# Steady-state attention pipeline: earlier scores and late-key products on TensorE, re-planned PSUM bank table, matching VectorE state update order

A Trainium2 kernel in raw Bass, reviewed for correctness before it was run.

## The reference

~~~python
import numpy as np
import jax
import jax.numpy as jnp
def _softmax(x, axis=-1):
    return jax.nn.softmax(x, axis=axis)
def _gelu(x):
    return jax.nn.gelu(x, approximate=True)
def _silu(x):
    return jax.nn.silu(x)
def _sigmoid(x):
    return jax.nn.sigmoid(x)
def _layernorm(x, axis=-1, eps=1e-05):
    m = jnp.mean(x, axis=axis, keepdims=True)
    v = jnp.var(x, axis=axis, keepdims=True)
    return (x - m) / jnp.sqrt(v + eps)
def _scatter_add(tgt, idx, src, axis=0):
    return tgt.at[idx].add(src)
def _segment_sum(src, seg, n):
    return jax.ops.segment_sum(src, seg, n)
kernel_name = 'mk_seq_preln_d1_jaxref_r4_5ae320'
def setup_inputs(seed: int=0):
    np.random.seed(seed)
    _w = jnp.asarray
    def _L0_attn_setup():
        import jax, jax.numpy as jnp
        import numpy as np
        B, N, DIM, H, DH = (1, 512, 256, 16, 64)
        EPS = 0.001
        def _split_heads(t):
            b, n, _ = t.shape
            return t.reshape(b, n, H, DH).transpose(0, 2, 1, 3)
        key = jax.random.key(seed)
        ks = jax.random.split(key, 6)
        x = jax.random.normal(ks[0], (B, N, DIM), dtype=jnp.float32)
        scale = 1.0 / np.sqrt(DIM)
        Wq = jax.random.normal(ks[1], (DIM, H * DH), dtype=jnp.float32) * scale
        Wk = jax.random.normal(ks[2], (DIM, H * DH), dtype=jnp.float32) * scale
        Wv = jax.random.normal(ks[3], (DIM, H * DH), dtype=jnp.float32) * scale
        Wo = jax.random.normal(ks[4], (H * DH, DIM), dtype=jnp.float32) * (1.0 / np.sqrt(H * DH))
        bo = jax.random.normal(ks[5], (DIM,), dtype=jnp.float32) * 0.01
        return {'x': x, 'Wq': Wq, 'Wk': Wk, 'Wv': Wv, 'Wo': Wo, 'bo': bo}
    _L0_attn_in = _L0_attn_setup()
    def _L0_ffn_setup():
        import jax, jax.numpy as jnp
        import numpy as np
        BLOCK = 16
        _GRID = jnp.array([0.0, 0.5, 1.0, 1.5, 2.0, 3.0, 4.0, 6.0], dtype=jnp.float32)
        _MID = jnp.array([0.25, 0.75, 1.25, 1.75, 2.5, 3.5, 5.0], dtype=jnp.float32)
        def fp4_quant_dequant(x):
            shape = x.shape
            xb = x.reshape(shape[:-1] + (shape[-1] // BLOCK, BLOCK))
            scale = jnp.max(jnp.abs(xb), axis=-1, keepdims=True) / 6.0
            scale = jnp.maximum(scale, jnp.float32(1e-12))
            xn = xb / scale
            idx = jnp.searchsorted(_MID, jnp.abs(xn))
            q = _GRID[idx] * jnp.sign(xn) * scale
            return q.reshape(shape)
        def fp4_linear(x, w):
            xq = fp4_quant_dequant(x)
            wq = fp4_quant_dequant(w)
            return jnp.einsum('bsk,nk->bsn', xq, wq)
        key = jax.random.key(seed)
        k1, k2, k3, k4 = jax.random.split(key, 4)
        H, I = (256, 704)
        x = jax.random.normal(k1, (4, 1024, H), dtype=jnp.float32)
        w_gate = jax.random.normal(k2, (I, H), dtype=jnp.float32) * 0.02
        w_up = jax.random.normal(k3, (I, H), dtype=jnp.float32) * 0.02
        w_down = jax.random.normal(k4, (H, I), dtype=jnp.float32) * 0.02
        return {'x': x, 'w_gate': w_gate, 'w_up': w_up, 'w_down': w_down}
    _L0_ffn_in = _L0_ffn_setup()
    _d = {'L0_attn_x': _L0_attn_in['x'], 'L0_attn_Wq': _L0_attn_in['Wq'], 'L0_attn_Wk': _L0_attn_in['Wk'], 'L0_attn_Wv': _L0_attn_in['Wv'], 'L0_attn_Wo': _L0_attn_in['Wo'], 'L0_attn_bo': _L0_attn_in['bo'], 'L0_ffn_w_gate': _L0_ffn_in['w_gate'], 'L0_ffn_w_up': _L0_ffn_in['w_up'], 'L0_ffn_w_down': _L0_ffn_in['w_down']}
    _x0 = _d['L0_attn_x']
    _d['L0_attn_x'] = jax.random.normal(jax.random.fold_in(jax.random.key(seed), 1), (16, 512, 256), dtype=_x0.dtype)
    del _x0
    return _d
def reference(L0_attn_x, L0_attn_Wq, L0_attn_Wk, L0_attn_Wv, L0_attn_Wo, L0_attn_bo, L0_ffn_w_gate, L0_ffn_w_up, L0_ffn_w_down):
    def _L0_attn_ref(x, Wq, Wk, Wv, Wo, bo):
        import jax, jax.numpy as jnp
        import numpy as np
        B, N, DIM, H, DH = (1, 512, 256, 16, 64)
        EPS = 0.001
        def _split_heads(t):
            b, n, _ = t.shape
            return t.reshape(b, n, H, DH).transpose(0, 2, 1, 3)
        b, n, _ = x.shape
        q = _split_heads(x @ Wq)
        k = _split_heads(x @ Wk)
        v = _split_heads(x @ Wv)
        q = jax.nn.relu(q) + EPS
        k = jax.nn.relu(k) + EPS
        k_cumsum = jnp.cumsum(k, axis=2)
        context = jnp.cumsum(jnp.einsum('bhnd,bhne->bhnde', k, v), axis=2)
        D_inv = 1.0 / jnp.einsum('bhnd,bhnd->bhn', k_cumsum, q)
        attn = jnp.einsum('bhnd,bhnde,bhn->bhne', q, context, D_inv)
        attn = attn.transpose(0, 2, 1, 3).reshape(b, n, H * DH)
        return attn @ Wo + bo
    def _L0_ffn_ref(x, w_gate, w_up, w_down):
        import jax, jax.numpy as jnp
        import numpy as np
        BLOCK = 16
        _GRID = jnp.array([0.0, 0.5, 1.0, 1.5, 2.0, 3.0, 4.0, 6.0], dtype=jnp.float32)
        _MID = jnp.array([0.25, 0.75, 1.25, 1.75, 2.5, 3.5, 5.0], dtype=jnp.float32)
        def fp4_quant_dequant(x):
            shape = x.shape
            xb = x.reshape(shape[:-1] + (shape[-1] // BLOCK, BLOCK))
            scale = jnp.max(jnp.abs(xb), axis=-1, keepdims=True) / 6.0
            scale = jnp.maximum(scale, jnp.float32(1e-12))
            xn = xb / scale
            idx = jnp.searchsorted(_MID, jnp.abs(xn))
            q = _GRID[idx] * jnp.sign(xn) * scale
            return q.reshape(shape)
        def fp4_linear(x, w):
            xq = fp4_quant_dequant(x)
            wq = fp4_quant_dequant(w)
            return jnp.einsum('bsk,nk->bsn', xq, wq)
        gate = fp4_linear(x, w_gate)
        y = fp4_linear(x, w_up)
        h = jax.nn.silu(gate) * y
        return fp4_linear(h, w_down)
    x = L0_attn_x
    x = x + _L0_attn_ref(_layernorm(x, axis=-1), L0_attn_Wq, L0_attn_Wk, L0_attn_Wv, L0_attn_Wo, L0_attn_bo)
    x = x + _L0_ffn_ref(_layernorm(x, axis=-1), L0_ffn_w_gate, L0_ffn_w_up, L0_ffn_w_down)
    return x
_drawn_inputs = setup_inputs
def setup_inputs(seed=0):
    import zlib
    import numpy as np
    out = dict(_drawn_inputs(seed))
    spreads = {}
    factors = {'L0_attn_bo': 5.269}
    for name, (base, spread) in spreads.items():
        noise = np.random.default_rng([zlib.crc32(name.encode()), seed]).standard_normal(out[name].shape)
        drawn = base * np.exp(spread * noise) if base else spread * noise
        out[name] = jnp.asarray(drawn.astype(out[name].dtype))
    for name, factor in factors.items():
        out[name] = (out[name] * factor).astype(out[name].dtype)
    return out
~~~

## The kernel before

This version passed the check below.

Parts that the change does not touch are left out, as marked.

~~~python
from contextlib import ExitStack
import concourse.bass as bass
from concourse import mybir
ALU = mybir.AluOpType
ACT = mybir.ActivationFunctionType
AX = mybir.AxisListType
F32 = mybir.dt.float32
F32R = mybir.dt.float32r
I32 = mybir.dt.int32
BF16 = mybir.dt.bfloat16
P = 128
HALF = 2
FP4_BLOCK = 16
QK_EPS = 0.001
LN_EPS = 1e-5
SCALE_FLOOR = 1e-12
SQUARE_SCALE = 2.0 ** 11 / 6.0 ** 0.5
SQUARE_SHIFT = 341.0 * 2.0 ** 14
TIE_DOWN = 1.0 - 2.0 ** -22
class Banks:
    def __init__(self, table):
        self.table = table
# ... lines 23 to 36 left out
def build_program(nc, x, Wq, Wk, Wv, Wo, bo, w_gate, w_up, w_down, out):
    SEQS, N, DIM = x.shape
    INNER = Wq.shape[1]
    FFN = w_gate.shape[0]
    DH = 64
    HEADS = INNER // DH
    PAIRS = HEADS // 2
    CHUNKS = N // P
    UNITS = CHUNKS // HALF
    ALL_CHUNKS = SEQS * CHUNKS
    ALL_HALVES = SEQS * UNITS
    KD = DIM // P
    KI = INNER // P
    KF = -(-FFN // P)
    FPAD = KF * P
    FH = FFN // 2
    VW = DH + 1
    XB, HB = DIM // FP4_BLOCK, FFN // FP4_BLOCK
    PAD_BLOCKS = (FPAD - FFN) // FP4_BLOCK
    HALF_PAIRS = PAIRS // 2
    HALF_COLS = HALF_PAIRS * VW
    HQ_GROUPS = [(0, 4), (4, KF)]
    LAST_HQ_GROUPS = [(0, 2), (2, KF)]
    END = ALL_CHUNKS - 2
    LAST = ALL_CHUNKS - 1
    GROUP = 32
    GROUPS = P // GROUP
    SENT_HQ = range(1, END - 3)
    SENT_ATTN = range(CHUNKS, END)
    WARM = CHUNKS
    LATE_HQ = range(1, END - 4, 2)
# ... lines 68 to 70 left out
    with ExitStack() as ctx:
        def sb(name, shape, dt=F32):
            return ctx.enter_context(nc.sbuf_tensor(name, shape, dt))
        def sem(name):
            return ctx.enter_context(nc.semaphore(name))
# ... lines 76 to 105 left out
        attn_away = nc.dram_tensor("attn_away", (P, INNER), F32, kind="Internal").ap()
# ... lines 107 to 124 left out
        hq_away = nc.dram_tensor("hq_away", (P, FPAD), F32, kind="Internal").ap()
        hqT_hi, hqT_lo = sb("hqT_hi", [P, KF, P], F32R), sb("hqT_lo", [P, KF, P], F32R)
        out_sb = sb("out_sb", [P, 2, DIM])
        banks_all = ctx.enter_context(nc.psum_tensor("bank", [P, 8, 512], F32))
# ... lines 129 to 161 left out
        x_amax_ready, x_scale_ready, x_inv_ready, x_scaled_ready = (
            sem("x_amax_ready"), sem("x_scale_ready"), sem("x_inv_ready"), sem("x_scaled_ready"))
        x_square_ready, x_round, x_grid_ready, xq_ready = (
            sem("x_square_ready"), sem("x_round"), sem("x_grid_ready"), sem("xq_ready"))
        xq_turned, xqT_hi_ready, xqT_ready = sem("xq_turned"), sem("xqT_hi_ready"), sem("xqT_ready")
        gate_done, up_done = sem("gate_done"), sem("up_done")
        silu_ready, hid_ready = sem("silu_ready"), sem("hid_ready")
        h_amax_ready, h_scale_ready, h_inv_ready, h_scaled_ready = (
            sem("h_amax_ready"), sem("h_scale_ready"), sem("h_inv_ready"), sem("h_scaled_ready"))
        h_square_ready, h_round, h_grid_ready, hq_ready = (
            sem("h_square_ready"), sem("h_round"), sem("h_grid_ready"), sem("hq_ready"))
        hq_turned, hqT_hi_ready, hqT_ready = sem("hq_turned"), sem("hqT_hi_ready"), sem("hqT_ready")
        attn_copied, hq_copied = sem("attn_copied"), sem("hq_copied")
        attn_blocks_ready, attn_sent, attn_back = (
            sem("attn_blocks_ready"), sem("attn_sent"), sem("attn_back"))
        down_done, out_ready = sem("down_done"), sem("out_ready")
        hq_blocks_ready, hq_sent, hq_back = sem("hq_blocks_ready"), sem("hq_sent"), sem("hq_back")
        out_stored = sems("out_stored", 2)
        def place(g):
            if g < WARM:
                return f"warm{g}"
            return g % CHUNKS if g < END else g - END + CHUNKS
        def unit_place(u, t):
            return place(HALF * (u - 1) + t) if u else "first"
        def hq_groups(n):
            return LAST_HQ_GROUPS if n == LAST else HQ_GROUPS
        def side_by_side(name, g, n):
            k = bank_of[name, place(g), n]
            assert bank_of[name, place(g), n + 1] == k + 1
            return banks_all[:, k:k + 2, 0:HALF_COLS]
        def exists(n, count):
            return 0 <= n < count
        def run_steps(step, even_step=None, odd_step=None):
            for g in range(END):
                (step if g < WARM or not even_step else odd_step if g % 2 else even_step)(*divmod(g, CHUNKS))
        QK_ORDER = [0, 4, 2, 6, 1, 5, 3, 7]
        FIRST_QK_ORDER = [0, 2, 4, 6, 1, 3, 5, 7]
        def qk_tile(u, n):
            return (QK_ORDER if u else FIRST_QK_ORDER)[n]
        first = [("x", "first", 0)] + [("v", "first", n) for n in range(2 * HALF)]
        first += [("qk", "first", n) for n in range(PAIRS)]
        warm = {
            "x": [(0,), (), (4,), ()],
            "scores": [(1, 2), (5, 6), (5, 6), (2, 3, 4, 5)],
            "k": [(3, 4), (7, 0), (7, 0), ()],
            "xq": [(5,), (1,), (1,), (6,)],
            "v": [(6, 7), (2, 3), (2, 3), (7, 0)],
            "kv": [(0, 1), (4, 5), (4, 5), ()],
            "av": [(2, 3, 4, 5), (6, 7, 0, 1), (6, 7, 0, 1), (1, 2, 3, 4)],
            "wo": [(2,), (2,), (5,), (6,)],
            "gate_up": [(7, 0, 1, 2), (0, 1, 2, 3), (3, 4, 5, 6), (3, 4, 5, 6)],
            "late_kv": [(), (3, 4), (2, 3), (0, 1)],
            "qk": [(), (3, 4, 5, 6, 4, 5, 6, 7), (), (6, 7, 0, 1, 7, 0, 1, 2)],
            "down": [(7,), (0,), (2,), (3,)],
        }
        steady = {
            "x": [(0,), (), (7,), ()],
            "scores": [(5, 3), (3, 6), (6, 2), (2, 5, 7, 3)],
            "k": [(1, 6), (4, 7), (0, 1), ()],
            "xq": [(4,), (4,), (5,), (0,)],
            "v": [(2, 7), (5, 0), (7, 3), (6, 0)],
            "kv": [(0, 1), (3, 4), (4, 5), ()],
            "av": [(3, 4, 5, 6), (6, 7, 1, 2), (6, 7, 0, 1), (1, 2, 4, 5)],
            "gate_up": [(7, 4, 5, 0), (7, 3, 5, 2), (5, 3, 6, 4), (4, 5, 3, 7)],
            "late_kv": [(), (1, 2), (3, 4), (0, 1)],
            "qk": [(), (5, 0, 5, 6, 4, 6, 0, 1), (), (7, 3, 7, 1, 6, 1, 2, 4)],
            "wo": [(3,), (2,), (6,), (2,)],
            "down": [(1,), (5,), (2,), (7,)],
        }
        end = {
            "late_kv": [(0, 1), (6, 7)],
            "scores": [(4, 2), (4, 5, 7, 6)],
            "k": [(3, 5)],
            "xq": [(6,), (0,), (2,), (5,)],
            "kv": [(0, 1)],
            "av": [(4, 5, 2, 3), (2, 3, 5, 6)],
            "attn": [(3, 2), (6, 4)],
            "wo": [(1,), (3,)],
            "hq": [(6, 1), (7, 1), (3, 0), (2, 1), (2, 1)],
            "gate_up": [(7, 6, 1, 7), (1, 0, 7, 2), (4, 2, 6, 5), (3, 4, 5, 0)],
            "down": [(4,), (1,), (6,), (3,), (3,)],
        }
        end_banks = {(name, CHUNKS + k, n): at for name, steps in end.items()
                     for k, places in enumerate(steps) for n, at in enumerate(places)}
        steady_banks = {(name, c, n): at for name, steps in steady.items()
                        for c, places in enumerate(steps) for n, at in enumerate(places)}
        warm_banks = {(name, f"warm{g}", n): at for name, steps in warm.items()
                      for g, places in enumerate(steps) for n, at in enumerate(places)}
        bank_of = {**in_turn(first, 8), **warm_banks, **steady_banks, **end_banks}
        bank_of.update({(name, f"warm{g}", n): bank_of["av", f"warm{g}", n] for name in ("attn", "hq")
                        for g in range(WARM) for n in range(2)})
        def key_rows(pair, late):
            at = DH * ((pair >= PAIRS // 2) != late)
            return slice(at, at + DH)
        def query_rows(pair, late):
            at = DH * ((pair % 2 == 1) != late)
            return slice(at, at + DH)
        def probs_cols(pair, odd, late):
            at = 512 * odd + (2 * (pair % (PAIRS // 2)) + late) * DH
            return slice(at, at + DH)
        def early_cols(pair):
            at = pair % 2 * 3 * DH
            return slice(at, at + DH)
        def late_cols(pair):
            at = pair % 2 * 3 * DH + (1 + pair // (PAIRS // 2)) * DH
            return slice(at, at + DH)
        probs_tiles = [probs[:, 6 * DH * n:6 * DH * (n + 1)] for n in range(4)]
        last_probs_tiles = [t[:].rearrange("p h d -> p (h d)")[:, 0:6 * DH]
                            for t in (x_in[0], x_in[1], xn, x_bias[0])]
        state_mid = probs[:, 1024:1024 + PAIRS * VW].rearrange("p (n e) -> p n e", e=VW)
        def key_order(pair):
            return slice(DH, 3 * DH) if pair >= PAIRS // 2 else slice(0, P)
        def key_cols(t, pair, late):
            at = t * P + DH * ((pair >= PAIRS // 2) != late)
            return slice(at, at + DH)
        ffn_jobs = [(which, j, 2 * DIM) for which in ("gate", "up") for j in range(KF // 2)]
        GATE_UP_JOBS = len(ffn_jobs)
        ffn_jobs += [("down", r, FFN) for r in range(KD)]
        JOBS_AT = {(0, "begin"): (0,), (0, "attend"): (1,), (1, "scores"): (2,), (1, "attend"): (3,),
                   (1, "project"): (4,), (1, "out"): (5,), (2, "out"): (6,), (3, "project"): (7,)}
        def jobs_at(g, place):
            return JOBS_AT.get((g, place), ())
        def first_turn_of(job):
            return job if job < GATE_UP_JOBS else GATE_UP_JOBS + (job - GATE_UP_JOBS) * len(HQ_GROUPS)
        w_scales = [h_scale[:], w_scale[:, 0, :], w_scale[:, 1, :], w_scale[:, 2, :]]
        w_stage = [hid[:], h_scaled[:], silu[:].rearrange("p h f -> p (h f)")]
        W_BANKS = [("xq", "warm0", 0), ("gate_up", "warm0", 0), ("xq", "warm1", 0), ("hq", "warm1", 0), ("hq", "warm1", 0), ("hq", "warm1", 0),
                   ("hq", "warm2", 0), ("gate_up", "warm2", 0), ("hq", "warm3", 1), ("hq", "warm3", 0)]
        def ffn_turns(job):
            which, j, _ = job
# ... lines 292 to 312 left out
        POOL_HQ = range(END - 3, END)
        POOL_ATTN = (END,)
# ... lines 315 to 456 left out
        def _(pe):
# ... lines 458 to 492 left out
            def project_v(b, c, u, t):
                for n in range(2):
# ... lines 495 to 503 left out
                    product(dst, lambda kt: xT_lo[:, kt, t, at], lambda kt: wv_hi[:, kt, cols], KD, last=True
                            ).then_inc(v_projected, 1)
            def project_qk(b, c, u, n0, n1):
                pe.wait_ge(xT_ready, 2 * u + 2)
                for n in range(n0, n1):
                    k = banks.take(pe, ("qk", unit_place(u, 1), n), b, qk_relu,
                                   lambda b, n=n: PAIRS * (UNITS * b + c // 2 + 1) + n + 1 if c != "first" else n + 1)
                    for s in range(2):
# ... lines 512 to 518 left out
                    last.then_inc(qk_projected, 1)
            def scores(b, c, g, u):
                t = c % 2
                pe.wait_ge(qk_ready, PAIRS * u + 4)
                to = [banks.take(pe, ("scores", place(g), odd), b, probs_ready,
                                 lambda b, odd=odd: 4 * (CHUNKS * b + c) + 2 * odd + 2) for odd in range(2)]
                for j in range(HALF_PAIRS):
# ... lines 526 to 536 left out
                last.then_inc(scores_done, 4)
            def last_scores(b, c, g, u, parts=range(2)):
                t = c % 2
                for n in parts:
                    pe.wait_ge(qk_ready, PAIRS * u + 4 * (n + 1))
                    to = [banks.take(pe, ("scores", place(g), 2 * n + odd), b, probs_ready,
                                        lambda b, m=2 * n + odd: 4 * (CHUNKS * b + c) + m + 1) for odd in range(2)]
                    for j in (2 * n, 2 * n + 1):
# ... lines 545 to 568 left out
            def keys_by_values(c, kv, late):
# ... lines 570 to 578 left out
                return last
            def late_keys(b, c, g):
                kv = [banks.take(pe, ("late_kv", place(g), n), b, state_ready, lambda b: (CHUNKS - 1) * b + c)
                      for n in range(2)]
                keys_by_values(c - 1, kv, True).then_inc(kv_done, 1)
            def attend(b, c, g, u, between):
# ... lines 585 to 591 left out
                early_keys()
                to = [[banks.take(pe, ("av", place(g), 2 * half + odd), b, attn_ready,
                                  lambda b, half=half: 2 * (CHUNKS * b + c) + half + 1) for odd in range(2)]
                      for half in range(2)]
# ... lines 596 to 604 left out
                for first in (True, False):
                    for half in range(2):
                        if not first:
                            pe.wait_ge(late_keys_done, 2 * ((CHUNKS - 1) * b + c) + half + 1)
                        for pair in range(HALF_PAIRS * half, HALF_PAIRS * (half + 1)):
# ... lines 610 to 613 left out
                for late in (False, True):
                    if not late and c == 0:
                        continue
                    if late:
# ... lines 618 to 631 left out
            def last_attend(b, c, g, u):
# ... lines 633 to 635 left out
                tiles = last_probs_tiles if g == LAST else probs_tiles
                to = [[banks.take(pe, ("av", place(g), 2 * half + odd), b, attn_ready,
                                  lambda b, half=half: 2 * (CHUNKS * b + c) + half + 1) for odd in range(2)]
                      for half in range(2)]
# ... lines 640 to 681 left out
            def project_out(b, c, g):
                k = banks.take(pe, ("wo", place(g), 0), b, x2_ready, lambda b: CHUNKS * b + c + 1)
                dst = bank[k][:, 0:DIM]
                pe.wait_ge(attnT_hi_ready, 2 * (g + 1))
# ... lines 686 to 690 left out
            def turn_xq(b, c, g):
# ... lines 692 to 695 left out
                last.then_inc(xq_turned, 1)
            def gate_up(b, c, g, half):
                cols = slice(half * FH, (half + 1) * FH)
                pe.wait_ge(xqT_hi_ready, g + 1)
                for s, (w_hi, w_lo, done, used) in enumerate(((wg_hi, wg_lo, gate_done, silu_ready),
                                                              (wu_hi, wu_lo, up_done, hid_ready))):
                    k = banks.take(pe, ("gate_up", place(g + 2), 2 * half + s), b, used,
                                   lambda b: 2 * (CHUNKS * b + c - 2) + half + 1)
                    dst = bank[k][:, 0:FH]
                    product(dst, lambda kt: xqT_hi[:, kt, :], lambda kt: w_hi[:, kt, cols], KD, first=True)
                    product(dst, lambda kt: xqT_hi[:, kt, :], lambda kt: w_lo[:, kt, cols], KD)
                    pe.wait_ge(xqT_ready, g + 1)
                    product(dst, lambda kt: xqT_lo[:, kt, :], lambda kt: w_hi[:, kt, cols], KD, last=True
                            ).then_inc(done, 1)
            def turn_hq(b, c, g, n):
                pe.wait_ge(hq_ready, g + 1 + n * (g == LAST))
                if g in POOL_HQ:
                    k = banks.take(pe, ("hq", place(g + 3), n), b, hq_copied,
                                   lambda b: 2 * (CHUNKS * b + c - 3 - POOL_HQ[0]) + n + 1)
                else:
                    k = banks.take(pe, ("hq", place(g + 3), n), b, hqT_ready,
                                   lambda b: 2 * (CHUNKS * b + c - 3) + n + 1)
                k0, k1 = hq_groups(g)[n]
                for kt in range(k0, k1):
                    last = pe.transpose(turn[k][:, kt - k0, :], hq[:, kt * P:(kt + 1) * P], ident[:])
                last.then_inc(hq_turned, 1)
            def down(b, c, g, between=None):
                k = banks.take(pe, ("down", place(g + 3), 0), b, out_ready, lambda b: CHUNKS * b + c - 2)
                dst = bank[k][:, 0:DIM]
                pe.wait_ge(hqT_hi_ready, 2 * (g + 1))
                high, rest = hqT_of(g)
                product(dst, lambda kt: high[:, kt, :], lambda kt: wd_hi[:, kt, :], KF, first=True)
                product(dst, lambda kt: high[:, kt, :], lambda kt: wd_lo[:, kt, :], KF - 1)
                if between:
                    between()
                pe.wait_ge(hqT_ready, 2 * (g + 1))
                product(dst, lambda kt: rest[:, kt, :], lambda kt: wd_hi[:, kt, :], KF, last=True
                        ).then_inc(down_done, 1)
            def idle_products(n, cols):
                for _ in range(n):
                    pe.matmul(bank[bank_of["qk", "first", 2]][:, 0:cols], state_flat[:, 0:P], state_flat[:, 0:cols],
                              start=True, stop=True)
            pe.wait_ge(state_cleared, 1)
            idle_products(3, 512)
            pe.wait_ge(constants_ready, 6)
            turn_x(0, "first", 0)
            idle_products(2, 256)
            project_first_v()
            pe.wait_ge(attn_w_ready, 3)
            project_qk(0, "first", 0, 0, 2)
            pe.wait_ge(attn_w_ready, 4)
            project_qk(0, "first", 0, 2, PAIRS)
            def turn_weights(jobs):
                for job in jobs:
                    pe.wait_ge(ffn_w_quantized, job + 1)
                    for m, (blocks, *_) in enumerate(ffn_turns(ffn_jobs[job])):
                        m += first_turn_of(job)
                        k = banks.take(pe, W_BANKS[m], 0, ffn_w_ready, lambda b, m=m: m + 1)
                        for col, place in blocks:
                            last = pe.transpose(turn[k][:, place, :], hq[:, col:col + P], ident[:])
                        last.then_inc(ffn_w_turned, 1)
            def step(b, c):
                g, u = CHUNKS * b + c, UNITS * b + c // 2
                gated, downed = exists(g - 2, ALL_CHUNKS), exists(g - 3, ALL_CHUNKS)
                project = c % 2 == 1
                def between():
                    if project:
                        project_qk(b, c, u + 1, 0, 1)
                turned_late = g >= WARM and c % 2 == 1
                if c % 2 == 0 and g <= WARM:
                    turn_x(b, c, u + 1)
                turn_weights(jobs_at(g, "begin"))
                if c:
                    late_keys(b, c, g)
                if c < CHUNKS - 1:
                    scores(b, c, g, u)
                    turn_k(b, c, g)
                else:
                    last_scores(b, c, g, u)
                turn_weights(jobs_at(g, "scores"))
                if gated and not turned_late:
                    turn_xq(b, c, g - 2)
                project_v(b, c, u + 1, c % 2)
                if c < CHUNKS - 1:
                    attend(b, c, g, u, between)
                else:
                    last_attend(b, c, g, u)
                if is_late(g - 1) and c % 2 == 0:
                    project_out(*divmod(g - 1, CHUNKS), g - 1)
                turn_weights(jobs_at(g, "attend"))
                if g == 2:
                    pe.wait_ge(ffn_w_ready, first_turn_of(GATE_UP_JOBS))
                for n in range(2):
                    if project:
                        project_qk(b, c, u + 1, 2 * n + (c == 1 and n == 0), 2 * n + 2)
                    if turned_late and n == 0:
                        if is_late(g - 1):
                            project_out(*divmod(g - 1, CHUNKS), g - 1)
                        turn_xq(b, c, g - 2)
                turn_weights(jobs_at(g, "project"))
                if down_step(g - 4) == g:
                    down(*divmod(g - 1, CHUNKS), g - 4)
                for n in range(2):
                    if gated:
                        gate_up(b, c, g - 2, n)
                    if g not in SENT_ATTN:
                        turn_attn(b, c, g, n)
                if project:
                    project_qk(b, c, u + 1, 4, 6)
                    if g == 3:
                        for m in range(2):
                            turn_hq(b, c, 0, m)
                    project_qk(b, c, u + 1, 6, PAIRS)
                if g == 3:
                    pe.wait_ge(ffn_w_ready, first_turn_of(len(ffn_jobs)))
                    pe.wait_ge(down_w_stacked, KD)
                if project and WARM < g < END - 1:
                    turn_x(*divmod(g + 1, CHUNKS), u + 2)
                if downed and down_step(g - 3) == g:
                    down(b, c, g - 3)
                turn_weights(jobs_at(g, "out"))
                if g == 0:
                    pe.wait_ge(wo_w_ready, 2)
                if not is_late(g):
                    project_out(b, c, g)
                turn_weights(jobs_at(g, "end"))
            run_steps(step)
            def step_of(n):
                return divmod(n, CHUNKS)
            def end_xq(n):
                turn_xq(*step_of(n + 2), n)
            def end_gate_up(n, half):
                gate_up(*step_of(n + 2), n, half)
            def end_hq(n, half):
                turn_hq(*step_of(n + 3), n, half)
            def end_down(n, between=None):
                down(*step_of(n + 3), n, between)
            FILL_BANK = 7
            def fill(n):
                banks.clear(pe, FILL_BANK)
                for _ in range(n):
                    pe.matmul(bank[FILL_BANK][:, 0:DIM], wo_hi[:, 0, 0:P], wo_hi[:, 1, :], start=True, stop=True)
            def end_turn_attn(n):
                for half in range(2):
                    turn_attn(*step_of(n), n, half)
            before, last = END, LAST
            u = before // HALF
            def beside_attention():
                late_keys(*step_of(last), last)
                end_gate_up(before - 2, 1)
            end_xq(before - 2)
            scores(*step_of(before), before, u)
            late_keys(*step_of(before), before)
            turn_k(*step_of(before), before)
            end_gate_up(before - 2, 0)
# ... lines 851 to 853 left out
            end_hq(before - 3, 1)
            last_scores(*step_of(last), last, u, (0,))
            end_turn_attn(before)
            last_scores(*step_of(last), last, u, (1,))
            end_down(before - 3)
            project_out(*step_of(before), before)
# ... lines 860 to 886 left out
        def _(act):
# ... lines 888 to 895 left out
            def relu_qk(c, u, n):
                m = qk_tile(u, n)
                act.wait_ge(qk_projected, PAIRS * u + n + 1)
                act.activation(flat(qkT[:, 2 * m:2 * m + 2, :]), bank[bank_of["qk", unit_place(u, 1), n]][:], ACT.Relu
                               ).then_inc(qk_relu, 1)
            def high_x(c, u):
# ... lines 902 to 995 left out
            def silu_of(n, half):
                act.wait_ge(gate_done, 2 * n + half + 1)
                if n:
                    act.wait_ge(hid_ready, 2 * (n - 1) + half + 1)
                act.activation(silu[:, half, :], bank[bank_of["gate_up", place(n + 2), 2 * half]][:, 0:FH],
                               ACT.Silu).then_inc(silu_ready, 1)
            def square_h(n):
# ... lines 1003 to 1010 left out
            def step(b, c):
                g, u = CHUNKS * b + c, UNITS * b + c // 2
                normed = exists(g - 1, ALL_CHUNKS)
                gated, downed = exists(g - 2, ALL_CHUNKS), exists(g - 3, ALL_CHUNKS)
                project = c % 2 == 1
                if c % 2 == 0:
                    high_x(c, u + 1)
                high_ffn_weights(jobs_at(g, "begin"))
                if c < CHUNKS - 1:
                    for n in range(2):
                        keys_to_tokens(b, c, n)
                high_ffn_weights(jobs_at(g, "scores"))
                if gated:
                    high_xq(g - 2)
# ... lines 1025 to 1036 left out
                for n in range(2):
                    if project:
                        if c == 1 and n == 0:
                            act.wait_ge(av_done, 2 * (g + 1))
                        relu_qk(c, u + 1, 2 * n)
                        relu_qk(c, u + 1, 2 * n + 1)
                if g == 3:
                    square_h(0)
                high_ffn_weights(jobs_at(g, "project"))
                if g == 2:
                    act.wait_ge(ffn_w_quantized, 6)
# ... lines 1048 to 1056 left out
                if g == 1:
                    square_weights(5)
                if project:
                    for n in range(4, PAIRS):
                        relu_qk(c, u + 1, n)
# ... lines 1062 to 1071 left out
            def even_step(b, c):
                g, u = CHUNKS * b + c, UNITS * b + c // 2
                high_x(c, u + 1)
                if g - 1 in SENT_ATTN:
                    high_sent_attn(g - 1)
                if g > WARM:
                    square_h(g - 3)
                for n in range(2):
                    keys_to_tokens(b, c, n)
                high_xq(g - 2)
                evacuate_v(c, u + 1, 0, 1 - c // 2)
                if not is_late(g - 1):
                    normalize_x2(g - 1)
                    square_x(g - 1)
# ... lines 1086 to 1175 left out
        def _(pool):
# ... lines 1177 to 1299 left out
            def step(b, c):
                g, u = CHUNKS * b + c, UNITS * b + c // 2
                project = c % 2 == 1
                if g == 0:
                    scale_weights((1,))
# ... lines 1305 to 1319 left out
                if g == 0:
                    scale_weights((2,))
                if project:
                    for n in range(4):
                        add_eps(u + 1, n)
# ... lines 1325 to 1328 left out
                if c % 2 == 1 and exists(u + 2, ALL_HALVES):
                    rstd_1(u + 2)
                if project:
                    for n in range(6, PAIRS):
                        add_eps(u + 1, n)
# ... lines 1334 to 1390 left out
        def _(dve):
# ... lines 1392 to 1506 left out
            def mask(g, n):
                b, c = divmod(g, CHUNKS)
                got = bank[bank_of["scores", place(g), n]]
                if n == 0 and g - 1 in SENT_ATTN:
                    dve.wait_ge(attn_sent, 48 * sent_attn(g))
# ... lines 1512 to 1527 left out
            def add_early(g):
# ... lines 1529 to 1534 left out
                else:
                    dve.tensor_tensor(mid, held, got, ALU.add).then_inc(state_mid_ready, 1)
            def add_late(g):
                b, c = divmod(g, CHUNKS)
                got = side_by_side("late_kv", g, 0)
                held, mid = (t.rearrange("p (n j) e -> p n (j e)", n=2) for t in (state[:], state_mid))
                dve.wait_ge(state_mid_ready, (CHUNKS - 1) * b + c)
                dve.wait_ge(kv_done, (CHUNKS - 1) * b + c)
                dve.tensor_tensor(held, mid, got, ALU.add).then_inc(state_ready, 1)
            def normalize(g, half):
                got = side_by_side("av", g, 2 * half).rearrange("p o (j e) -> p o j e", e=VW)
                inv = inv_den[:, 8 * half:8 * half + 8].rearrange("p (o j a) -> p o j a", o=2, a=1)
                to = attn[:, half * 512:(half + 1) * 512].rearrange("p (j o e) -> p o j e", o=2, e=DH)
# ... lines 1548 to 1562 left out
            def add_x(g):
                b, c = divmod(g, CHUNKS)
                dve.wait_ge(wo_done, g + 1)
                dve.wait_ge(x_bias_ready, g // HALF + 1)
                dve.tensor_tensor(x2_of(g), bank[bank_of["wo", place(g), 0]][:, 0:DIM], x_bias[c // 2][:, c % 2, :],
                                  ALU.add).then_inc(x2_ready, 1)
                dve.wait_ge(x2_ready, g + 1)
# ... lines 1570 to 1589 left out
            def gated_by_silu(g, half):
# ... lines 1591 to 1594 left out
                dve.tensor_tensor(hid[:, half * FH:(half + 1) * FH], silu[:, half, :],
                                  bank[bank_of["gate_up", place(g + 2), 2 * half + 1]][:, 0:FH],
                                  ALU.mult).then_inc(hid_ready, 1)
            def begin_h(g):
# ... lines 1599 to 1634 left out
            def step(b, c):
# ... lines 1636 to 1644 left out
                if c:
                    add_late(g)
                mask(g, 0)
                if normed:
                    variance(g - 1)
                for n in range(1, 2 if c < CHUNKS - 1 else 4):
                    mask(g, n)
                low_ffn_weights(jobs_at(g, "scores"))
                if is_step(0):
                    low_wo(0)
# ... lines 1655 to 1672 left out
                if normed and g > 2:
                    end_x(g - 1)
                if not is_step(3):
                    normalize(g, 0)
                    normalize(g, 1)
# ... lines 1678 to 1683 left out
                    end_x(0)
                    quantize_begin(5)
                if is_step(2):
                    quantize_end(6)
                    begin_x(1)
                if is_step(3):
                    dve.wait_ge(ffn_w_quantized, len(ffn_jobs))
                    begin_h(0)
                    low_ffn_weights(jobs_at(3, "project"))
                    round_h(0)
                if not is_step(3):
                    low_ffn_weights(jobs_at(g, "project"))
                for half in range(2):
                    if gated:
                        gated_by_silu(g - 2, half)
                    low_attn(g, half)
                if is_step(3):
                    for n in range(2):
                        low_hq(0, n)
                if is_step(0):
                    low_ffn_weights(jobs_at(g, "attend"))
                    quantize_end(2)
                    quantize_begin(3)
                if is_step(1):
                    quantize_end(5)
                if is_step(2):
                    end_x(1)
                if norm:
                    ln1_begin(u + 2, par)
                    dve.wait_ge(ln1_stats, u + 3)
                if norm:
                    ln1_var_of(u + 2)
                if is_step(3):
                    begin_h(1)
                low_ffn_weights(jobs_at(g, "out"))
                if downed:
                    residual(g - 3)
                add_x(g)
                if is_step(0):
                    quantize_end(3)
            def even_step(b, c):
                g, u = CHUNKS * b + c, UNITS * b + c // 2
                low_x(c, u + 1)
                if c:
                    add_late(g)
                mask(g, 0)
                mask(g, 1)
                if not is_late(g - 1):
                    variance(g - 1)
                low_xq(g - 2)
                round_h(g - 3)
                add_early(g)
                if not is_late(g - 1):
                    begin_x(g - 1)
                normalize(g, 0)
                normalize(g, 1)
                block_attn(g)
                if not is_late(g - 1):
                    end_x(g - 1)
                block_hq(g - 3)
                if is_late(g - 1):
                    add_x(g - 1)
                    variance(g - 1)
                gated_by_silu(g - 2, 0)
                gated_by_silu(g - 2, 1)
            def odd_step(b, c):
                g, u = CHUNKS * b + c, UNITS * b + c // 2
                add_late(g)
                for n in range(2 if c < CHUNKS - 1 else 4):
                    mask(g, n)
                if is_late(g - 2):
                    begin_x(g - 2)
                begin_h(g - 3)
                if c < CHUNKS - 1:
                    add_early(g)
                if is_late(g - 2):
                    end_x(g - 2)
                round_h(g - 3)
                normalize(g, 0)
                normalize(g, 1)
                add_x(g - 1)
                variance(g - 1)
                low_xq(g - 2)
                block_hq(g - 3)
                block_attn(g)
                begin_x(g - 1)
                residual(g - 4)
                if exists(u + 2, ALL_HALVES):
                    ln1_begin(u + 2, c // 2)
                    dve.wait_ge(ln1_stats, u + 3)
                    ln1_var_of(u + 2)
                end_x(g - 1)
                gated_by_silu(g - 2, 0)
                gated_by_silu(g - 2, 1)
                begin_h(g - 2)
                if g == END - 1:
                    round_h(g - 2)
                residual(g - 3)
                if not is_late(g):
                    add_x(g)
            run_steps(step, even_step, odd_step)
            before, last = END, LAST
            low_xq(before - 2)
            variance(before - 1)
            add_late(before)
            mask(before, 0)
            mask(before, 1)
            begin_x(before - 1)
            gated_by_silu(before - 2, 0)
            add_early(before)
            add_late(last)
            end_x(before - 1)
            normalize(before, 0)
            normalize(before, 1)
            gated_by_silu(before - 2, 1)
            dve.wait_ge(x_bias_ready, ALL_HALVES)
            dve.wait_ge(xT_turned, ALL_HALVES)
            mask(last, 0)
            begin_h(before - 2)
            mask(last, 1)
            mask(last, 2)
            mask(last, 3)
            round_h(before - 2)
            residual(before - 3)
            add_x(before)
# ... lines 1809 to 1844 left out
_INS = ["L0_attn_x", "L0_attn_Wq", "L0_attn_Wk", "L0_attn_Wv", "L0_attn_Wo", "L0_attn_bo",
        "L0_ffn_w_gate", "L0_ffn_w_up", "L0_ffn_w_down"]
def kernel(**inputs):
# ... lines 1848 to 1853 left out
    for name in _INS:
        a = _np.ascontiguousarray(inputs[name])
        arrays[f"in_{name}"] = a
        args.append(nc.dram_tensor(f"in_{name}", a.shape, _mybir.dt.from_np(a.dtype), kind="ExternalInput").ap())
    args.append(nc.dram_tensor("out", inputs["L0_attn_x"].shape, _mybir.dt.float32, kind="ExternalOutput").ap())
# ... lines 1859 to 1862 left out
~~~

## The change

In steady steps TensorE computes the next chunk's scores inside the current chunk's `attend`, through the `between` callback. Chunk 1's full scores move into chunk 0's step, and the first half of chunk 3's scores moves into chunk 2's step. Chunk 0's late-key product also moves to directly after its `attend`, and VectorE folds it into `state` in the same step. The steady bank table is re-planned so the longer-lived score banks do not collide with `av`, `wo`, `gate_up`, `v` and `qk`; warm-up and end tables stay as they are.

~~~diff
--- before.py
+++ after.py
@@ -215,18 +215,18 @@
             "down": [(7,), (0,), (2,), (3,)],
         }
         steady = {
             "x": [(0,), (), (7,), ()],
-            "scores": [(5, 3), (3, 6), (6, 2), (2, 5, 7, 3)],
-            "k": [(1, 6), (4, 7), (0, 1), ()],
+            "scores": [(5, 3), (2, 7), (6, 2), (2, 3, 5, 6)],
+            "k": [(1, 6), (3, 4), (0, 1), ()],
             "xq": [(4,), (4,), (5,), (0,)],
-            "v": [(2, 7), (5, 0), (7, 3), (6, 0)],
+            "v": [(2, 7), (6, 5), (7, 3), (4, 7)],
             "kv": [(0, 1), (3, 4), (4, 5), ()],
-            "av": [(3, 4, 5, 6), (6, 7, 1, 2), (6, 7, 0, 1), (1, 2, 4, 5)],
-            "gate_up": [(7, 4, 5, 0), (7, 3, 5, 2), (5, 3, 6, 4), (4, 5, 3, 7)],
-            "late_kv": [(), (1, 2), (3, 4), (0, 1)],
-            "qk": [(), (5, 0, 5, 6, 4, 6, 0, 1), (), (7, 3, 7, 1, 6, 1, 2, 4)],
-            "wo": [(3,), (2,), (6,), (2,)],
+            "av": [(3, 4, 5, 6), (6, 7, 1, 2), (6, 7, 0, 1), (0, 1, 2, 3)],
+            "gate_up": [(4, 5, 6, 0), (7, 3, 5, 2), (5, 6, 7, 4), (4, 5, 3, 7)],
+            "late_kv": [(), (0, 1), (3, 4), (0, 1)],
+            "qk": [(), (5, 0, 5, 6, 4, 6, 0, 1), (), (7, 5, 7, 6, 4, 1, 2, 6)],
+            "wo": [(3,), (4,), (6,), (3,)],
             "down": [(1,), (5,), (2,), (7,)],
         }
         end = {
             "late_kv": [(0, 1), (6, 7)],
@@ -757,38 +757,47 @@
             def step(b, c):
                 g, u = CHUNKS * b + c, UNITS * b + c // 2
                 gated, downed = exists(g - 2, ALL_CHUNKS), exists(g - 3, ALL_CHUNKS)
                 project = c % 2 == 1
+                steady = g >= WARM
                 def between():
-                    if project:
+                    if steady:
+                        if c == 0:
+                            scores(b, c + 1, g + 1, u)
+                        elif c == 2:
+                            last_scores(b, c + 1, g + 1, u, (0,))
+                    elif project:
                         project_qk(b, c, u + 1, 0, 1)
-                turned_late = g >= WARM and c % 2 == 1
+                turned_late = steady and c % 2 == 1
                 if c % 2 == 0 and g <= WARM:
                     turn_x(b, c, u + 1)
                 turn_weights(jobs_at(g, "begin"))
-                if c:
+                if c and not (steady and c == 1):
                     late_keys(b, c, g)
                 if c < CHUNKS - 1:
-                    scores(b, c, g, u)
+                    if not (steady and c == 1):
+                        scores(b, c, g, u)
                     turn_k(b, c, g)
                 else:
-                    last_scores(b, c, g, u)
+                    last_scores(b, c, g, u, (1,) if steady else range(2))
                 turn_weights(jobs_at(g, "scores"))
                 if gated and not turned_late:
                     turn_xq(b, c, g - 2)
                 project_v(b, c, u + 1, c % 2)
                 if c < CHUNKS - 1:
                     attend(b, c, g, u, between)
                 else:
                     last_attend(b, c, g, u)
+                if steady and c == 0:
+                    late_keys(b, c + 1, g + 1)
                 if is_late(g - 1) and c % 2 == 0:
                     project_out(*divmod(g - 1, CHUNKS), g - 1)
                 turn_weights(jobs_at(g, "attend"))
                 if g == 2:
                     pe.wait_ge(ffn_w_ready, first_turn_of(GATE_UP_JOBS))
                 for n in range(2):
                     if project:
-                        project_qk(b, c, u + 1, 2 * n + (c == 1 and n == 0), 2 * n + 2)
+                        project_qk(b, c, u + 1, 2 * n + (c == 1 and n == 0 and not steady), 2 * n + 2)
                     if turned_late and n == 0:
                         if is_late(g - 1):
                             project_out(*divmod(g - 1, CHUNKS), g - 1)
                         turn_xq(b, c, g - 2)
@@ -1737,8 +1746,10 @@
                     begin_x(g - 1)
                 normalize(g, 0)
                 normalize(g, 1)
                 block_attn(g)
+                if c == 0:
+                    add_late(g + 1)
                 if not is_late(g - 1):
                     end_x(g - 1)
                 block_hq(g - 3)
                 if is_late(g - 1):
@@ -1747,9 +1758,10 @@
                 gated_by_silu(g - 2, 0)
                 gated_by_silu(g - 2, 1)
             def odd_step(b, c):
                 g, u = CHUNKS * b + c, UNITS * b + c // 2
-                add_late(g)
+                if c > 1:
+                    add_late(g)
                 for n in range(2 if c < CHUNKS - 1 else 4):
                     mask(g, n)
                 if is_late(g - 2):
                     begin_x(g - 2)
~~~

## The check

The check is the build for the chip, then a run in the instruction-level simulator with its race detector on. The run must end, and the outputs must be finite and agree with the reference within bounds. The ways it can end:

A. it passes
B. a data race: two accesses to the same memory (SBUF, PSUM or DRAM) that nothing orders, a PSUM bank conflict among them
C. a semaphore race: a wait that different increments can meet, or an increment or clear that is not ordered with a wait and can change what the wait sees
D. deadlock or hang: instructions wait on each other for ever, whether the build finds the cycle, the simulator stops, or the run times out
E. NaN or inf turns up in an output or on the way
F. wrong values: finite, but they differ from the reference by more than the check allows
G. a read of memory that was never written or still holds another tile's data, or an access out of bounds
H. the build refuses the kernel: no space, an operand or instruction that the hardware rules do not allow, or a check of the builder such as low-precision accumulation
I. the chip stops the program with an error

## The review, before the run

**Work issued exactly once.** Steady covers g = 4..61.
- At c = 0 (g = 4..60) `scores(b, c + 1, g + 1, u)` serves 5..61, and `not (steady and c == 1)` skips those.
- At c = 2 (6..58) part `(0,)` serves 7..59, and the c = 3 step issues `(1,)`.
- Chunks 62 and 63 use the unchanged end code.
- `u` is the same for c and c+1 in both cases.
- `project_qk` tile 0 leaves `between` at steady c = 1, and `and not steady` restores it in the loop.
- The local `steady` shadows a dict that `step` never reads.

**Late keys and state.** PE issues `late_keys` once for each c = 1..3, so `kv_done` still reaches 3b+c in order. VectorE matches it with `add_late(g + 1)` at c = 0 and `if c > 1` in the odd step. `late_keys` has no visible key wait of its own, but it still follows `attend`. `add_late(g+1)` overwrites `state` only after `normalize(g, …)`, so the previous sequence's `last_attend` has finished. It reads `state_mid`, at probs columns 1024 and up, after waiting on `state_mid_ready`.

**Probs.** VectorE still runs `mask(g+1)` after `normalize(g)`, so early scores touch only PSUM. `scores_done` no longer implies that `gate_up(g-2)` or `project_out(g-1)` ended. VectorE observes those through `gated_by_silu` and `add_x` before the next mask.

**Adjacent banks.** New `av` (0,1),(2,3) and `late_kv` (0,1) satisfy the assertion in `side_by_side`.

**Bank walk: each take and the holder it waits for.**
- c = 0: early scores (2,7) wait for `v` evacuation. Late keys (0,1) wait for `add_early`. `wo` 3 waits for `normalize(g,0)`. `gate_up` 4,5,6 wait for normalize, and 0 waits for `add_late(g+1)`, which precedes `add_x` on VectorE.
- c = 1: `k` 3 waits for `add_x(g-2)` and 4 for silu. `v` 6 waits for silu and 5 for gated half 0. `kv` (3,4) waits for key evacuation. `av` 6 waits for `v` n=0, 7 and 2 for masks, and 1 for `add_late`. `wo` 3 and `xq` 4 wait for `add_early`.
- c = 2: scores (2,3) wait for `mask(g,1)` and `v` n=1. `wo` 4 waits for `add_early`. `gate_up` 5 waits for `add_early`, 6 and 7 for normalize, and 4 for `add_x(g-1)`, which precedes gated.
- c = 3: late keys wait for normalize(g-1). Scores (5,6) wait for silu and gated half 0. `av` waits for `add_late` and masks 0 and 1. `qk` 7 waits for `v` n=1 and 5 for mask 2. `wo` 6 waits for mask 3. `qk` 4 waits for silu half 0.
- End: `wo` for 61 sits in bank 4. `scores(62)` takes (4,2) and waits for `add_x(61)`, the last operation of VectorE's step 61.

No holder above needs later TensorE work in the visible orders.

**Accumulation.** Open `av` groups (3,4,5,6) and (6,7,0,1) share no bank with the early scores (2,7) and (2,3). The first matmul's bit clearing, per bank and quadrant in the Trainium skill's "PSUM — Partial Sum Buffer", therefore cannot hit them.

**Least trusted: ScalarE's order, partly hidden.**
- At c = 0 `v` n=1 must be evacuated before anything that waits on the rest of `attend(g)`. At c = 2 the old `av` already needed bank 7 from `v` n=0, which `evacuate_v(c, u + 1, 0, 1 - c // 2)` evacuates. The same call evacuates n=1 at c = 0.
- At g = 4, `square_x(3)` follows that call. It needs `begin_x(3)`, after `add_early(4)`, which needs only `early_keys`.
- At c = 1 and c = 3, `v` n=1 must precede relu 0. The old c = 1 table forced it before relu 1.
- At c = 3, silu half 0 must precede relu 4. The old table forced it only before relu 7.

A different hidden order would deadlock, but the natural order follows TensorE's issue order. Shapes, dtypes and arithmetic are unchanged.

A 74%, B 6%, C 2%, D 13%, E 1%, F 2%, G 1%, H 1%, I 0%.

Forecast: A.

## The result

The version passed the check.

## An earlier try

An earlier version of this change deadlocked:

~~~text
DeadlockException: Deadlock detected!
simulate(): machine quiescent with 5 timeline(s) still parked — deadlock:
  core 0 I-149: parked on SemWait { wait: SyncWait { sync_type: semaphore, id: 201, ant_name: Some("hq_blocks_ready"), wait_mode: sem_ge_imm, wait_value: Some(4), wait_reg: None }, receive_overhead_ns: 0 }
  core 0 I-21138: parked on SemWait { wait: SyncWait { sync_type: semaphore, id: 179, ant_name: Some("gate_done"), wait_mode: sem_ge_imm, wait_value: Some(9), wait_reg: None }, receive_overhead_ns: 4 }
  core 0 I-23656: parked on SemWait { wait: SyncWait { sync_type: semaphore, id: 164, ant_name: Some("ln2_var"), wait_mode: sem_ge_imm, wait_value: Some(6), wait_reg: None }, receive_overhead_ns: 8 }
  core 0 I-25888: parked on SemWait { wait: SyncWait { sync_type: semaphore, id: 160, ant_name: Some("wo_done"), wait_mode: sem_ge_imm, wait_value: Some(6), wait_reg: None }, receive_overhead_ns: 11 }
  core 0 I-3453: parked on SemWait { wait: SyncWait { sync_type: semaphore, id: 145, ant_name: Some("probs_ready"), wait_mode: sem_ge_imm, wait_value: Some(29), wait_reg: None }, receive_overhead_ns: 12 }
  Core 0: PE waits for DVE, DVE waits for PE.
[cut]
~~~

From that version to this one:

~~~diff
--- before.py
+++ after.py
@@ -219,19 +219,19 @@
             "scores": [(5, 3), (2, 7), (6, 2), (2, 3, 5, 6)],
             "k": [(1, 6), (3, 4), (0, 1), ()],
             "xq": [(4,), (4,), (5,), (0,)],
             "v": [(2, 7), (6, 5), (7, 3), (4, 7)],
             "kv": [(0, 1), (3, 4), (4, 5), ()],
             "av": [(3, 4, 5, 6), (6, 7, 1, 2), (6, 7, 0, 1), (0, 1, 2, 3)],
             "gate_up": [(4, 5, 6, 0), (7, 3, 5, 2), (5, 6, 7, 4), (4, 5, 3, 7)],
             "late_kv": [(), (0, 1), (3, 4), (0, 1)],
             "qk": [(), (5, 0, 5, 6, 4, 6, 0, 1), (), (7, 5, 7, 6, 4, 1, 2, 6)],
-            "wo": [(3,), (2,), (4,), (2,)],
+            "wo": [(3,), (4,), (6,), (3,)],
             "down": [(1,), (5,), (2,), (7,)],
         }
         end = {
             "late_kv": [(0, 1), (6, 7)],
             "scores": [(4, 2), (4, 5, 7, 6)],
             "k": [(3, 5)],
             "xq": [(6,), (0,), (2,), (5,)],
             "kv": [(0, 1)],
             "av": [(4, 5, 2, 3), (2, 3, 5, 6)],
~~~

## Which parts matter

Each of these was run through the same check:

- the change without its part at lines 219 to 228 (from `"scores": [(5, 3), (3, 6), (6, 2), (2, 5, 7, 3)],`) of the kernel before: deadlocked ("DeadlockException: Deadlock detected! / simulate(): machine quiescent with 10 timeline(s) still parked — deadlock: /   core 0 I-21061: parked on SemWait { wait: SyncWait { sync_type: semaphore, id: 179, ant_name: Some("gate_done"), wait_mode: sem_ge_imm, wait_value: Some(5), wait_reg: None }, receive_overhead_ns: 4 }")
- the change without its part at lines 761 to 764 (from `def between():`) of the kernel before: deadlocked ("DeadlockException: Deadlock detected! / simulate(): machine quiescent with 33 timeline(s) still parked — deadlock: /   core 0 I-1675: parked on DeviceAcquire { device: Engine { engine: PE, component: WAIT_STAGE }, role: OTHER, parts: DeviceParts { mask: 65535, mode: 0 } }")
- the change without its part at lines 768 to 774 (from `if c:`) of the kernel before: failed with a data race ("PsumBankConflict: PSUM bank conflict (core 0): DVE READ(bank) and the earlier PE WRITE(bank) both use PSUM bank 3, partitions 0-31, and nothing orders them: the earlier instruction is PE instruction #1643 and engine DVE is only synchronized with PE instructions through #1630. Two engines may not access one 2048-byte PSUM bank within the same 32-partition quadrant at the same time, reads included and whether or not their bytes overlap (here partitions 0-63 on PE and 0-127 on DVE): the bank is one single-ported RAM per partition and the hardware does not a")

## Why

**The late output projection (`wo`) against the early scores.** The earlier try decides this place, and it differs only in the `wo` row.
- PE order in step 6: `attend` runs `between`, which issues `last_scores(b, c + 1, g + 1, u, (0,))`. That gives bank 2 to chunk 7's score tile 0. `if is_late(g - 1) and c % 2 == 0:` then issues `project_out` for chunk 5, whose `wo` bank was also 2.
- The take waits for the holder's release, `4 * (CHUNKS * b + c) + m + 1` = 4·7 + 0 + 1 = 29. That is the printed wait on `probs_ready`.
- VectorE order: `add_x(5)` stands in `even_step` of step 6 and waits for `wo_done` 6, also printed. `mask(7, 0)`, chunk 7's tile 0, stands in the following `odd_step`.
- So PE waited for a mask that VectorE reaches only after the projection PE had not issued. `is_late` is left out, but the value 29 fits only a projection issued after the early scores.
- The parked wait on `gate_done` 9 is chunk 4, half 0. PE issues that `gate_up` later in step 6, so it follows from the same stop.
- By reading, the earlier try's entry for place 3 had the same fault: chunk 7's `wo` in bank 2 would meet chunk 9's early scores in (2, 7).

Now place 1 uses bank 4. Its previous holder is `kv` (4, 5), freed by `add_early(g)`, which precedes `add_x(g - 1)` in `even_step`. Place 3 uses bank 3, held by `av` (3, 4, 5, 6) and freed by `normalize(g, 0)`, also earlier. Place 2 uses bank 6, held by chunk 3's score tile 3, and all the masks stand before `add_x(g - 1)` in `odd_step`.

**Early scores against open `av` groups.** In the old table chunk 1's scores sit in (3, 6) and chunk 0's `av` in (3, 4, 5, 6). Both are now taken inside one `attend`. If the scores come first, `av` waits for `mask(g + 1, …)`, which VectorE reaches after `normalize(g, …)`. If `av` comes first and is unfinished when `between` runs, the scores wait for a `normalize` that needs the rest of `attend`. Leaving the table out deadlocked with `gate_done` 5 parked: chunk 2, half 0, which PE issues in step 4, the first steady step. That fits, but PE's own parked line is not printed.

**Each product issued once.** Without the edited `between`, nothing issues chunk 1's early scores while the guards still skip them at their old place, and the run deadlocked. The omitted range probably held `steady = g >= WARM` too. The name would then reach the table, which is truthy, and disturb warm-up as well. The output does not say which effect stopped it.

Without the guards at `if c and not (steady and c == 1):`, late keys and scores are issued twice, and the run ended in a conflict on bank 3. One reading that fits: `kv_done` is 3 after warm-up, 4 after step 4 and 5 after the repeat. `add_late(6)` waits for 5 and could then read `late_kv` (3, 4) before that write is ordered. The message does not name the tiles.

**VectorE's moved `add_late`.** Place 0's fourth `gate_up` tile, which belongs to chunk `g - 2`, takes bank 0, held by `late_kv` (0, 1). Its release is `state_ready` from `add_late(g + 1)`, which now precedes `gated_by_silu(g - 2, 1)` in `even_step`. Left in the odd step, it would come after that consumer and close a cycle (not run).

**Not settled.** The VectorE edits were never left out alone. The table was left out only as a whole, and the three `wo` entries changed together, so whether place 2 had to move from 4 to 6 is open. `Banks.take`, `evacuate_v`, `is_late` and the call site of `between` are left out.

## On a chip

No chip run is shown. The race detector passed the bank order, and the Trainium skill's page "PSUM — Partial Sum Buffer" says that two engines on one bank and 32-partition quadrant at the same time raise an error, mostly with wrong data read or writes dropped. Whether the earlier scores gain any time is not shown by anything here.

## The review in hindsight

The forecast was right. What decided it was the bank walk: for the takes it listed it named the previous holder or the operation that frees it, and for a few it compared that operation's place with the consumer of the new tile. The clause "`wo` 4 waits for `add_early`" covers the place where the earlier try stopped, and "`wo` 3 waits for `normalize(g,0)`" covers the like place one step pair later.

Its count of what is issued once covered the place where the run without the guards failed. Its check of the open `av` groups against the early scores covered the one where the old table probably fails.

The ranking left one place thin. It put least trust in ScalarE's partly hidden order, which was fair. The earlier try shows that a place in the printed orders was fragile too: a late `project_out` issued after early scores whose masks come a step later. The review gave that one clause per step and did not say that bank 2 there would deadlock.

## What to carry to other kernels

When a product is moved a step earlier and its consumer is not, its PSUM bank stays held until that consumer runs in the old step. For every later take of that bank, find the operation that frees it and check that it stands before the first wait on the new taker's result in the consumer engine's order.
Include work issued late, such as a projection carried into the next step: it may now come after the moved product.
Then count that each moved product is issued exactly once. Leaving out the lines with the new call deadlocked here, and leaving out the guards that skip the old calls gave a bank conflict.
